# A change to a kernel

A Trainium2 kernel in raw Bass. Each change is traced through the code before it is run; then its result is given, and at the end why.

## The inputs

From the reference program:

~~~python
kernel_name = 'mk_perceiver_d2_seqx_r8_2f6557'
~~~

The reference program's inputs, by name, type and shape:

~~~text
x: float32 [64, 64, 128]
ctx_1024: float32 [64, 128, 128]
mask_1x1xSxS2_ik0: int32 [1, 1, 64, 128]
L0_xattn_Wq: float32 [128, 128]
L0_xattn_bq: float32 [128]
L0_xattn_Wk: float32 [128, 128]
L0_xattn_bk: float32 [128]
L0_attn_conv_w: float32 [3, 128, 4]
L0_attn_conv_b: float32 [3, 128]
L0_attn_wr_w: float32 [3, 128, 128]
L0_attn_wr_b: float32 [3, 128]
L0_attn_wi_w: float32 [3, 128, 128]
L0_attn_wi_b: float32 [3, 128]
L0_attn_log_a: float32 [3, 128]
L0_attn_wo_w: float32 [3, 128, 128]
L0_attn_norm_w: float32 [3, 128]
L0_attn_norm_out_w: float32 [128]
L0_ffn_gate_w: float32 [8, 128]
L0_ffn_w_gate: float32 [8, 512, 128]
L0_ffn_w_up: float32 [8, 512, 128]
L0_ffn_w_down: float32 [8, 128, 512]
L1_xattn_values_weight: float32 [8, 8]
L1_xattn_keys_weight: float32 [8, 8]
L1_xattn_queries_weight: float32 [8, 8]
L1_xattn_fc_weight: float32 [128, 128]
L1_attn_ln_g: float32 [128]
L1_attn_ln_b: float32 [128]
L1_attn_W_in: float32 [512, 128]
L1_attn_b_in: float32 [512]
L1_attn_conv_w: float32 [256, 1, 4]
L1_attn_conv_b: float32 [256]
L1_attn_A: float32 [256, 16]
L1_attn_Bm: float32 [256, 16]
L1_attn_W_c: float32 [256, 256]
L1_attn_b_c: float32 [256]
L1_attn_W_d: float32 [256, 256]
L1_attn_b_d: float32 [256]
L1_attn_log_delta: float32 [256]
L1_attn_W_out: float32 [128, 256]
L1_attn_b_out: float32 [128]
L1_ffn_rn_g: float32 [128]
L1_ffn_rn_b: float32 [128]
L1_ffn_router_w: float32 [8, 128]
L1_ffn_router_b: float32 [8]
L1_ffn_ln_g: float32 [8, 128]
L1_ffn_ln_b: float32 [8, 128]
L1_ffn_w1: float32 [8, 128, 512]
L1_ffn_b1: float32 [8, 512]
L1_ffn_w2: float32 [8, 512, 128]
L1_ffn_b2: float32 [8, 128]
~~~

## The kernel

This version passes the check below. Parts that the changes do not touch are left out, as marked.

~~~python
from contextlib import ExitStack
import numpy as np
import concourse.bass as bass
from concourse import mybir
F32 = mybir.dt.float32
BF16 = mybir.dt.bfloat16
ALU = mybir.AluOpType
ACT = mybir.ActivationFunctionType
AX_X = mybir.AxisListType.X
ds = bass.ds
P = 128
D = 128
B, S, KV = 64, 64, 128
TILES = B * S // P
TPI = 8
BPI = 2 * TPI
N = TPI * P
STEPS = TILES // TPI
HALF = N // 2
# ... lines 20 to 23 left out
HEADS, HD = 16, 8
# ... lines 25 to 48 left out
    def sem(name):
        taken.append(nc.alloc_semaphore(prefix + name))
        return taken[-1]
    return sem
class Steps:
    def __init__(self, eng, sem, j=0, per=0, base=0):
        self.eng, self.sem, self.j, self.per, self.base, self.k = eng, sem, j, per, base, 0
    def done(self, ins):
        self.k += 1
        ins.then_inc(self.sem, 1)
        self.eng.wait_ge(self.sem, self.j * self.per + (self.base + self.k))
    def close(self):
        assert self.k == self.per, (self.k, self.per)
class Chip:
    def __init__(self, nc, ctx):
        self.nc = nc
        def sb(name, shape, dt=F32):
            return ctx.enter_context(nc.sbuf_tensor("c_" + name, shape, dt))
        self.x = sb("x", [P, TILES, D])
        self.xn = sb("xn", [P, TPI, D])
# ... lines 69 to 76 left out
        self.ident = sb("ident", [P, P])
# ... lines 78 to 83 left out
        sb = lambda name, shape: ctx.enter_context(self.nc.sbuf_tensor("c_" + name, shape, F32))
# ... lines 85 to 87 left out
    def weight(self, name, rows=P):
        a, b = AT[name]
        return self.w[0:rows, a:b]
def norm_stats(chip, steps, jn, mv_ready):
    nc = chip.nc
    for t in range(TPI):
        last = nc.vector.bn_stats(chip.stats[:, t, :], chip.x[:, ds(jn * TPI + t, 1), :])
    steps.done(last)
    nc.vector.tensor_copy(chip.spare[:], chip.stats[:, 0, 0:1])
    for t in range(TPI):
        last = nc.vector.bn_aggr(chip.mv[:, t, :], chip.stats[:, t, :])
    last.then_inc(mv_ready, 1)
def norm_rstd(chip, pool, j, mv_ready, pool_steps, rstd_ready):
    nc = chip.nc
    pool.wait_ge(mv_ready, j + 1)
    pool_steps.done(nc.gpsimd.tensor_tensor(chip.ve[:], chip.mv[:, :, 1], chip.eps[:], ALU.add))
    nc.gpsimd.tensor_tensor(chip.rstd[:], chip.ve[:], chip.neghalf[:], ALU.pow).then_inc(rstd_ready, 1)
def norm_rows(chip, dve, jn, j, rstd_ready, xn_ready):
    nc = chip.nc
    dve.wait_ge(rstd_ready, j + 1)
    for t in range(TPI):
        last = nc.vector.tensor_scalar(chip.xn[:, t, :], chip.x[:, ds(jn * TPI + t, 1), :], chip.mv[:, t, 0:1],
                                       chip.rstd[:, t:t + 1], ALU.subtract, ALU.mult)
    last.then_inc(xn_ready, 1)
# ... lines 112 to 117 left out
def stage_load(chip, x_dram, pack_dram, fetch=None):
    nc = chip.nc
    with ExitStack() as ctx:
        sem = semaphores(nc, ctx, "")
        x_in, x_first, w_in = sem("ld_x"), sem("ld_x0"), sem("ld_w")
        made, mv_ready, rstd_ready, xn_ready = sem("ld_made"), sem("ld_mv"), sem("ld_rstd"), sem("ld_xn")
        dve_steps, pool_steps = sem("ld_dve"), sem("ld_pool")
# ... lines 125 to 154 left out
def stage_cross0(chip, ctx_dram, ctxT_dram, fetch):
    nc = chip.nc
    SCALE = 1.0 / 32.0
    with ExitStack() as ctx:
        def sb(name, shape, dt=F32):
            return ctx.enter_context(nc.sbuf_tensor("a_" + name, shape, dt))
        def bank(name, shape):
            return ctx.enter_context(nc.psum_tensor("a_" + name, shape, F32))
        sem = semaphores(nc, ctx, "a_")
        ctx_n = sb("ctx_n", [P, BPI, D])
        ctx_t = sb("ctx_t", [P, BPI * KV])
        xT = sb("xT", [P, N])
        qT = sb("qT", [P, N])
        kT = sb("kT", [P, BPI * KV])
        prob = sb("prob", [P, TPI, KV])
        probT = sb("probT", [P, N])
        top = sb("top", [P, TPI])
        negtop = sb("negtop", [P, TPI])
        total = sb("total", [P, TPI])
        share = sb("share", [P, TPI])
# ... lines 175 to 177 left out
        bank_o = [bank(f"o{u}", [P, 4, D]) for u in range(2)]
        ctxT_in, ctx_in = sem("ctxT_in"), sem("ctx_in")
        xT_ps, xT_sb, q_ps, q_sb, k_ps, k_sb = (sem(n) for n in ("xT_ps", "xT_sb", "q_ps", "q_sb", "k_ps", "k_sb"))
        scores, negtop_ready, prob_sb, probT_ps, probT_sb = (
            sem(n) for n in ("scores", "negtop", "prob_sb", "probT_ps", "probT_sb"))
        o_ps, x_done = sem("o_ps"), sem("x_done")
        mv_ready, rstd_ready, xn_ready = sem("mv"), sem("rstd"), sem("xn")
        dve_steps, pool_steps = sem("dve"), sem("pool")
# ... lines 186 to 290 left out
def stage_recurrence(chip):
    nc = chip.nc
    LOG_A_MIN, LOG_SUM_MIN = float(np.log(1e-7)), -80.0
    with ExitStack() as ctx:
        def sb(name, shape, dt=F32):
            return ctx.enter_context(nc.sbuf_tensor("b_" + name, shape, dt))
        def bank(name, shape):
            return ctx.enter_context(nc.psum_tensor("b_" + name, shape, F32))
        sem = semaphores(nc, ctx, "b_")
# ... lines 300 to 319 left out
        const, rate_e, rate_l, rate_done = sem("const"), sem("rate_e"), sem("rate_l"), sem("rate")
        xT_ps, hT_ready, xc_ready, gates_ps, gates_sb = (sem(n) for n in ("xT_ps", "hT", "xc", "gates_ps", "gates_sb"))
# ... lines 322 to 324 left out
        z_ready, zT_ps = sem("z"), sem("zT_ps")
        mv_ready, rstd_ready, xn_ready = sem("mv"), sem("rstd"), sem("xn")
        dve_steps, pool_steps = sem("dve"), sem("pool")
# ... lines 328 to 363 left out
        def _(act):
# ... lines 365 to 376 left out
            with act.Fori(0, STEPS) as j:
# ... lines 378 to 380 left out
                for l in range(LAYERS):
                    for u in range(2):
# ... lines 383 to 385 left out
                        nc.scalar.activation(g[:, u, :], bank_i[u][:], ACT.Sigmoid,
                                             bias=chip.weight("ib")[:, l:l + 1]).then_inc(gates_sb, 1)
# ... lines 388 to 426 left out
        def _(dve):
# ... lines 428 to 432 left out
            with dve.Fori(0, STEPS) as j:
# ... lines 434 to 474 left out
                jn = (j + 1) % STEPS
# ... lines 476 to 481 left out
                for u in range(2):
                    dve.wait_ge(zT_ps, j * 2 + u + 1)
                    rows = chip.x[:, ds(j * TPI + 4 * u, 4), :]
# ... lines 485 to 487 left out
def stage_experts0(chip):
# ... lines 489 to 491 left out
    M = I0 // P
    TE = TPI * E0
    with ExitStack() as ctx:
        def sb(name, shape, dt=F32):
            return ctx.enter_context(nc.sbuf_tensor("c0_" + name, shape, dt))
        def bank(name, shape):
            return ctx.enter_context(nc.psum_tensor("c0_" + name, shape, F32))
        sem = semaphores(nc, ctx, "c0_")
        xT = sb("xT", [P, N])
# ... lines 501 to 504 left out
        share = sb("share", [P, TPI])
# ... lines 506 to 532 left out
        const, made = sem("const"), sem("made")
        xT_ps, xT_sb, logits, shifted_ready, raised_ready, aff_ready = (
            sem(n) for n in ("xT_ps", "xT_sb", "logits", "shifted_s", "raised_s", "aff_s"))
# ... lines 536 to 538 left out
        selT_ps, selT_sb, y_ps, y_sb, out_ps, x_done = (sem(n) for n in ("selT_ps", "selT_sb", "y_ps", "y_sb", "out_ps", "x_done"))
        mv_ready, rstd_ready, xn_ready = sem("mv"), sem("rstd"), sem("xn")
        dve_steps, pool_steps = sem("dve"), sem("pool")
# ... lines 542 to 544 left out
        def _(pe):
            pe.wait_ge(chip.ffn0_in, 16 * 3)
            with pe.Fori(0, STEPS) as j:
                for u in range(2):
                    for t in range(4):
                        last = nc.tensor.transpose(bank_x[u][:, t * P:(t + 1) * P], chip.xn[:, 4 * u + t, :], chip.ident[:])
                    last.then_inc(xT_ps, 1)
                pe.wait_ge(xT_sb, j * 2 + 2)
# ... lines 553 to 557 left out
                nc.tensor.transpose(bank_x[1][:, 0:P], aff_w[:], chip.ident[:]).then_inc(affT_ps, 1)
                pe.wait_ge(key_ready, j + 1)
                nc.tensor.transpose(bank_x[0][:, 0:P], key_w[:], chip.ident[:]).then_inc(keyT_ps, 1)
                pe.wait_ge(sel_ready, j + 1)
                for q in range(4):
                    for n in range(4):
                        t, half = 4 * (q // 2) + n, slice(64 * (q % 2), 64 * (q % 2) + 64)
# ... lines 565 to 608 left out
                for u in range(2):
# ... lines 610 to 615 left out
                    last.then_inc(out_ps, 1)
                pe.wait_ge(xn_ready, j + 1)
        @block.scalar
        def _(act):
            with act.Fori(0, STEPS) as j:
                for u in range(2):
                    act.wait_ge(xT_ps, j * 2 + u + 1)
                    nc.scalar.activation(xT[:, u * HALF:(u + 1) * HALF], bank_x[u][:], ACT.Identity).then_inc(xT_sb, 1)
                act.wait_ge(shifted_ready, j + 1)
                nc.scalar.activation(raised[:], shifted[:], ACT.Exp).then_inc(raised_ready, 1)
                for q in range(4):
                    act.wait_ge(xe_ps, j * 4 + q + 1)
                    to = xe[:].rearrange("p e (t g) c -> p e t g c", g=2)[:, :, 4 * (q // 2):4 * (q // 2) + 4, q % 2, :]
                    nc.scalar.activation(to.rearrange("p e t c -> p t e c"),
                                         spread[q][:].rearrange("p (t e c) -> p t e c", t=4, e=E0),
                                         ACT.Identity).then_inc(xe_sb, 1)
                for u in range(2):
                    act.wait_ge(selT_ps, j * 2 + u + 1)
                    nc.scalar.activation(selT[:, u * HALF:(u + 1) * HALF], bank_x[u][:], ACT.Identity).then_inc(selT_sb, 1)
                def copy_answers(e):
                    act.wait_ge(yT_ps, j * E0 + e + 1)
                    nc.scalar.activation(yT[:, :, e, :], bank_y[e % 2][:, 0:COLS].rearrange("p (b c) -> p b c", c=CAP),
                                         ACT.Identity).then_inc(yT_sb, 1)
# ... lines 639 to 644 left out
                for q in range(0, 4, 2):
                    act.wait_ge(y_ps, j * 4 + q + 1)
                    nc.scalar.activation(y[:, 4 * q:4 * q + 4, :].rearrange("p b d -> p (b d)"), spread[q][:],
                                         ACT.Identity).then_inc(y_sb, 1)
                    act.wait_ge(y_ps, j * 4 + q + 2)
                    nc.scalar.activation(y[:, 4 * q + 4:4 * q + 8, :].rearrange("p b d -> p (b d)"), spread[q + 1][:],
                                         ACT.Identity).then_inc(y_sb, 1)
        @block.gpsimd
        def _(pool):
            nc.gpsimd.iota(slot_i[:], [[1, CAP]], base=1, channel_multiplier=0).then_inc(made, 1)
            nc.gpsimd.memset(fresh[:], 1.0).then_inc(made, 1)
            nc.gpsimd.memset(aff_w[:], 0.0).then_inc(const, 1)
            nc.gpsimd.memset(key_w[:], 0.0).then_inc(const, 1)
            pool.wait_ge(made, 2)
            nc.gpsimd.tensor_copy(slot[:], slot_i[:]).then_inc(const, 1)
            nc.gpsimd.memset(fresh[:].rearrange("p (b s) -> p b s", s=S)[:, :, 0], 0.0).then_inc(const, 1)
            with pool.Fori(0, STEPS) as j:
                pool.wait_ge(sel_ready, j + 1)
                nc.gpsimd.tensor_tensor(selg[:], sel[:],
                                        aff_w[:, 0:TE].unsqueeze(2).broadcast_to([P, TE, CAP]),
                                        ALU.mult).then_inc(selg_ready, 1)
                norm_rstd(chip, pool, j, mv_ready, Steps(pool, pool_steps, j, 1), rstd_ready)
        @block.vector
        def _(dve):
            dve.wait_ge(const, 4)
            with dve.Fori(0, STEPS) as j:
                steps = Steps(dve, dve_steps, j, 12)
                scores = bank_x[0][:, 0:TE].rearrange("p (t e) -> p t e", e=E0)
                along = lambda ap: ap.unsqueeze(2).broadcast_to([P, TPI, E0])
# ... lines 674 to 677 left out
                steps.done(nc.vector.tensor_reduce(total[:], raised[:], AX_X, ALU.add))
                steps.done(nc.vector.reciprocal(share[:], total[:]))
                nc.vector.tensor_tensor(aff, raised[:], along(share[:]), ALU.mult).then_inc(aff_ready, 1)
# ... lines 681 to 683 left out
                for rnd, left in enumerate((left1, left2)):
                    nc.vector.tensor_copy(chip.spare[:], chip.stats[:, 0, 0:1])
                    for g in range(2):
                        last = nc.vector.max(best[:, rnd, g, :], src[:, g * S:(g + 1) * S])
                    steps.done(last)
                    nc.vector.tensor_copy(chip.spare[:], chip.stats[:, 0, 0:1])
                    for g in range(2):
                        last = nc.vector.match_replace(left[:, g * S:(g + 1) * S], best[:, rnd, g, :],
                                                       src[:, g * S:(g + 1) * S], -1.0)
                    steps.done(last)
                    src = left
                steps.done(nc.vector.tensor_scalar(chosen[:], left2[:], 0.0, None, ALU.is_lt))
                steps.done(nc.vector.tensor_tensor_scan(count[:], fresh[:], chosen[:], 0.0, ALU.mult, ALU.add))
                nc.vector.tensor_tensor(key, count[:], chosen[:], ALU.mult).then_inc(key_ready, 1)
                dve.wait_ge(keyT_ps, j + 1)
                steps.done(nc.vector.tensor_copy(keyT[:], bank_x[0][:, 0:TE]))
                if_free = nc.vector.tensor_tensor(sel[:], keyT[:].unsqueeze(2).broadcast_to([P, TE, CAP]),
                                                  slot[:].unsqueeze(1).broadcast_to([P, TE, CAP]), ALU.is_equal)
                if_free.then_inc(sel_ready, 1)
                jn = (j + 1) % STEPS
                norm_stats(chip, steps, jn, mv_ready)
                for i in range(len(parts)):
                    dve.wait_ge(silu_ready, j * len(parts) + i + 1)
                    nc.vector.tensor_tensor(h[:, i % 2, :], silu[:, i % 2, :], bank_u[i % 2][:], ALU.mult).then_inc(h_ready, 1)
                for u in range(2):
                    dve.wait_ge(out_ps, j * 2 + u + 1)
                    rows = chip.x[:, ds(j * TPI + 4 * u, 4), :]
                    nc.vector.tensor_tensor(rows, bank_y[u][:].rearrange("p (t d) -> p t d", d=D), rows,
                                            ALU.add).then_inc(x_done, 1)
                dve.wait_ge(x_done, j * 2 + 2)
                norm_rows(chip, dve, jn, j, rstd_ready, xn_ready)
                steps.close()
def stage_heads(chip, ctxT_dram, mask_dram, fetch):
# ... lines 717 to 723 stand in the diff
        def sb(name, shape, dt=F32):
            return ctx.enter_context(nc.sbuf_tensor("d_" + name, shape, dt))
        sem = semaphores(nc, ctx, "d_")
        ctx_t = sb("ctx_t", [P, BPI * KV])
        mask_i = sb("mask_i", [P, KV], mybir.dt.int32)
# ... lines 729 to 736 stand in the diff
        top = sb("top", [P, UNITS, UP])
        negtop = sb("negtop", [P, UNITS, UP])
        prob = sb("prob", [P, DEEP, UP, KV])
# ... lines 740 to 753 stand in the diff
        block = ctx.enter_context(nc.Block())
        @block.sync
# ... lines 756 to 800 stand in the diff
                            h = 2 * (UP * g + i)
                            last = nc.tensor.matmul(bank_e[s % DEEP][:, i * KV:(i + 1) * KV],
                                                    qd[:, b, h:h + 2, :].rearrange("p h q -> p (h q)"),
                                                    kT[:, b * KV:(b + 1) * KV], start=False, stop=(i == UP - 1),
                                                    skip_group_check=True)
                        last.then_inc(energy, 1)
                    if DEEP - 1 <= s < UNITS + DEEP - 1:
                        s1 = s - (DEEP - 1)
                        pe.wait_ge(prob_ready, j * UNITS + s1 + 1)
                        for i in range(UP):
                            last = nc.tensor.transpose(bank_t[s1 % 2][:, i * P:(i + 1) * P], prob[:, s1 % DEEP, i, :], chip.ident[:])
                        last.then_inc(probT_ps, 1)
# ... lines 813 to 819 stand in the diff
                            at = (b % 2) * PAIRS * 2 * VW + (UP * g + i) * 2 * VW
                            h = 2 * (UP * g + i)
                            last = nc.tensor.matmul(bank_o[(b // 2) % 2][:, at:at + 2 * VW], probT[:, s2 % 2, i * P:(i + 1) * P],
# ... lines 823 to 950 stand in the diff
    C = CH // P
    with ExitStack() as ctx:
        def sb(name, shape, dt=F32):
            return ctx.enter_context(nc.sbuf_tensor("e_" + name, shape, dt))
        sem = semaphores(nc, ctx, "e_")
        xi = sb("xi", [P, TPI, D])
        stats = sb("stats", [P, TPI, 6])
        mv = sb("mv", [P, TPI, 2])
        ve = sb("ve", [P, TPI])
        rstd = sb("rstd", [P, TPI])
        xT = sb("xT", [P, 2, HALF])
        xp = sb("xp", [P, 2, C, HALF])
        xc = sb("xc", [P, 2, C, HALF])
        gate = sb("gate", [P, 2, C, HALF])
        sd = sb("sd", [P, 2, C, HALF])
        y = sb("y", [P, 2, C, HALF])
        keep = sb("keep", [P, C, HALF])
        fresh = sb("fresh", [P, HALF])
        delta = sb("delta", [P, C])
        ab = sb("ab", [P, C * SN])
        coef = sb("coef", [P, C])
        bias = sb("bias", [P, 4, D])
        bk = [[ctx.enter_context(nc.psum_tensor(f"e_bk{u}{i}", [P, HALF], F32)) for i in range(4)] for u in range(2)]
        const, delta_a, coef_a, bias_in, keep_ready = sem("const"), sem("delta_a"), sem("coef_a"), sem("bias_in"), sem("keep_s")
        xT_ps, xT_sb, xp_ps, xp_sb, gate_ps, gate_sb, xc_ready, xs_ready = (
            sem(n) for n in ("xT_ps", "xT_sb", "xp_ps", "xp_sb", "gate_ps", "gate_sb", "xc_s", "xs_s"))
        cd_ps, sd_ready, y_ready, out_ps, x_done = (sem(n) for n in ("cd_ps", "sd_s", "y_s", "out_ps", "x_done"))
        mv_ready, rstd_ready, xn_ready = sem("mv_s"), sem("rstd_s"), sem("xn_s")
        mv2_ready, rstd2_ready, xi_ready = sem("mv2"), sem("rstd2"), sem("xi_s")
        dve_steps, pool_steps, first_steps = sem("dve"), sem("pool"), sem("first")
        block = ctx.enter_context(nc.Block())
        batches = lambda ap: ap.rearrange("p (b s) -> p b s", s=S)
        def inner_stats(steps):
            for t in range(TPI):
                last = nc.vector.bn_stats(stats[:, t, :], chip.xn[:, t, :])
# ... lines 986 to 990 left out
        def inner_rows():
            for t in range(TPI):
                last = nc.vector.tensor_scalar(xi[:, t, :], chip.xn[:, t, :], mv[:, t, 0:1], rstd[:, t:t + 1],
                                               ALU.subtract, ALU.mult)
            last.then_inc(xi_ready, 1)
        def inner_rstd(pool, steps):
            steps.done(nc.gpsimd.tensor_tensor(ve[:], mv[:, :, 1], chip.eps[:], ALU.add))
            nc.gpsimd.tensor_tensor(rstd[:], ve[:], chip.neghalf[:], ALU.pow).then_inc(rstd2_ready, 1)
        @block.sync
        def _(sp):
            sp.wait_ge(const, 1)
            for t in range(4):
                sp.dma_start(bias[0:1, t, :], b_out_dram).then_inc(bias_in, 16)
        @block.tensor
        def _(pe):
            pe.wait_ge(bias_in, 64)
            with pe.Fori(0, STEPS) as j:
                pe.wait_ge(xi_ready, j + 1)
                for u in range(2):
                    for t in range(4):
                        last = nc.tensor.transpose(bk[u][0][:, t * P:(t + 1) * P], xi[:, 4 * u + t, :], chip.ident[:])
                    last.then_inc(xT_ps, 1)
                for u in range(2):
                    pe.wait_ge(xT_sb, j * 2 + u + 1)
# ... lines 1015 to 1027 left out
                for u in range(2):
# ... lines 1029 to 1036 left out
                    last.then_inc(out_ps, 1)
        @block.scalar
        def _(act):
            nc.scalar.activation(delta[:], chip.weight("log_delta"), ACT.Exp).then_inc(delta_a, 1)
            act.wait_ge(delta_a, 1)
            nc.scalar.activation(delta[:], delta[:], ACT.Ln, bias=1.0).then_inc(delta_a, 1)
            act.wait_ge(delta_a, 2)
            nc.scalar.activation(delta[:], delta[:], ACT.Exp, scale=-1.0).then_inc(delta_a, 1)
            with act.Fori(0, STEPS) as j:
                for u in range(2):
                    act.wait_ge(xT_ps, j * 2 + u + 1)
                    nc.scalar.activation(xT[:, u, :], bk[u][0][:], ACT.Identity, scale=chip.weight("in_g"),
                                         bias=chip.weight("in_b")).then_inc(xT_sb, 1)
                for u in range(2):
                    for c in range(C):
                        act.wait_ge(xp_ps, j * 4 + 2 * u + c + 1)
                        nc.scalar.activation(xp[:, u, c, :], bk[u][1 + c][:], ACT.Identity,
                                             bias=chip.weight("b_in")[:, c:c + 1]).then_inc(xp_sb, 1)
                for u in range(2):
                    for c in range(C):
                        act.wait_ge(gate_ps, j * 4 + 2 * u + c + 1)
                        nc.scalar.activation(gate[:, u, c, :], bk[u][(3 + c) % 4][:], ACT.Sigmoid,
                                             bias=chip.weight("b_in")[:, C + c:C + c + 1]).then_inc(gate_sb, 1)
# ... lines 1060 to 1063 left out
                for u in range(2):
                    act.wait_ge(cd_ps, j * 2 + u + 1)
                    for c in range(C):
                        nc.scalar.activation(sd[:, u, c, :], bk[u][(3 + c) % 4][:], ACT.Sigmoid,
                                             bias=chip.weight("b_d")[:, c:c + 1]).then_inc(sd_ready, 1)
        @block.gpsimd
        def _(pool):
            nc.gpsimd.memset(bias[:], 0.0).then_inc(const, 1)
            nc.gpsimd.memset(fresh[:], 1.0).then_inc(pool_steps, 1)
            pool.wait_ge(pool_steps, 1)
            nc.gpsimd.memset(batches(fresh[:])[:, :, 0], 0.0).then_inc(const, 1)
# ... lines 1075 to 1083 left out
        def _(dve):
            steps = Steps(dve, first_steps)
            dve.wait_ge(delta_a, 3)
            dve.wait_ge(const, 2)
# ... lines 1088 to 1094 left out
            with dve.Fori(0, STEPS) as j:
                steps = Steps(dve, dve_steps, j, 12)
                jn = (j + 1) % STEPS
                rows = chip.x[:, ds(j * TPI, TPI), :]
# ... lines 1099 to 1129 left out
                for u in range(2):
                    dve.wait_ge(out_ps, j * 2 + u + 1)
                    rows = chip.x[:, ds(j * TPI + 4 * u, 4), :]
# ... lines 1133 to 1140 left out
def stage_experts1(chip, router_b_dram, b2_dram):
    nc = chip.nc
    M = I1 // P
    TE = TPI * E1
    BIG = 1e30
    with ExitStack() as ctx:
        def sb(name, shape, dt=F32):
            return ctx.enter_context(nc.sbuf_tensor("f_" + name, shape, dt))
        def bank(name, shape):
            return ctx.enter_context(nc.psum_tensor("f_" + name, shape, F32))
        sem = semaphores(nc, ctx, "f_")
# ... lines 1152 to 1156 left out
        xT = sb("xT", [P, N])
# ... lines 1158 to 1165 left out
        two = sb("two", [P, TPI, 8])
# ... lines 1167 to 1170 left out
        share = sb("share", [P, TPI])
# ... lines 1172 to 1178 left out
        const, bias_in, rn_ready, bias_ps, w1_ready, two_set = (
            sem(n) for n in ("const", "bias_in", "rn_s", "bias_ps", "w1_s", "two_s"))
        xT_ps, xT_sb, logits, diff_ready, raised_ready, comb_ready, combT_ps, combT_sb, b2_ps, b2_done = (
            sem(n) for n in ("xT_ps", "xT_sb", "logits", "diff_s", "raised_s", "comb_s", "combT_ps", "combT_sb", "b2_ps", "b2_done"))
        h_ps, h_ready, y_ps, x_done = (sem(n) for n in ("h_ps", "h_s", "y_ps", "x_done"))
        mv_ready, rstd_ready, xn_ready = sem("mv_s"), sem("rstd_s"), sem("xn_s")
        mv2_ready, rstd2_ready, xi_ready = sem("mv2"), sem("rstd2"), sem("xi_s")
        dve_steps, pool_steps, first_steps = sem("dve"), sem("pool"), sem("first")
# ... lines 1187 to 1267 left out
        def _(act):
            with act.Fori(0, STEPS) as j:
# ... lines 1270 to 1274 left out
                for k, (e, u) in enumerate(units):
# ... lines 1276 to 1278 left out
                    for m in range(M):
                        act.wait_ge(h_ps, j * (U * M) + (k * M + m + 1))
                        nc.scalar.activation(h[:, k % 2, m, :], bank_h[m][:], ACT.Gelu,
                                             bias=b1[:, e * M + m:e * M + m + 1]).then_inc(h_ready, 1)
# ... lines 1283 to 1297 left out
        def _(dve):
# ... lines 1299 to 1313 left out
            with dve.Fori(0, STEPS) as j:
# ... lines 1315 to 1336 left out
                jn = (j + 1) % STEPS
# ... lines 1338 to 1378 left out
        chip = Chip(nc, ctx)
        first = lambda sp: fetch_ffn0(chip, sp, a["ffn0_gate"], a["ffn0_up"], a["ffn0_down"])
# ... lines 1381 to 1401 left out
    rows = lambda a: wide(a.reshape(-1, P, a.shape[-1]))
# ... lines 1403 to 1450 left out
~~~

## The check

Each version is built for the chip and then run in the instruction-level simulator with its race detector on. The run must end, and the outputs must be finite and agree with the reference within bounds. A version can fail by a data race, a semaphore race, a deadlock, NaN or inf, wrong values, a read of memory that it has not written, or a refusal by the build. The simulator fills memory that was never written with NaN and refuses most reads of bytes that still belong to an earlier tile.

## Change 1, to the kernel above

~~~diff
--- before.py
+++ after.py
@@ -717,7 +717,14 @@
     nc = chip.nc
     PAIRS, UP = HEADS // 2, 4
     UNITS = BPI * PAIRS // UP
-    DEEP = 4
+    DEEP = 3
+    HB = BPI // 2
+    HU = UNITS // 2
+    HALVES = 2 * STEPS
+    PREP = {0: ("x", 0), 1: ("k", 0), 2: ("k", 1), 3: ("q", 0), 4: ("v", 0), 5: ("v", 1)}
+    EXTRA = {s: (1, *what) for s, what in PREP.items()}
+    EXTRA |= {HU: (2, "x", 0), HU + 1: (2, "k", 0), HU + 2: (2, "k", 1), HU + 3: (2, "q", 0),
+              HU + 5: (2, "v", 0), HU + 6: (2, "v", 1), HU + 8: (0, "z", 0), HU + 10: (0, "out", 0)}
     VW = HD + 1
     SCALE = float(1.0 / np.sqrt(D))
     with ExitStack() as ctx:
@@ -729,8 +736,8 @@
         mask_add = sb("mask_add", [P, UP, KV], BF16)
         ident_b = sb("ident_b", [P, P], BF16)
         own = sb("own", [P, HEADS])
-        xT = sb("xT", [P, N])
-        qT = sb("qT", [P, N])
+        xT = sb("xT", [P, HALF])
+        qT = sb("qT", [P, HALF])
         qd = sb("qd", [P, BPI, HEADS, S])
         kT = sb("kT", [P, BPI * KV])
         v = sb("v", [P, BPI, HEADS, VW])
@@ -740,14 +747,15 @@
         probT = sb("probT", [P, 2, UP * P])
         share = sb("share", [P, 2, 2, PAIRS])
         z = sb("z", [P, TPI, PAIRS, 2, HD])
-        zT = sb("zT", [P, N])
+        zT = sb("zT", [P, HALF])
         bk = [ctx.enter_context(nc.psum_tensor(f"d_bk{i}", [P, HALF], F32)) for i in range(8)]
-        bank_t, bank_o, bank_e = bk[0:2], bk[2:4], bk[4:8]
+        bank_t, bank_o, bank_e, bank_s = bk[0:2], bk[2:4], bk[4:7], bk[7]
         const, const2, mask_in, mask_ready = sem("const"), sem("const2"), sem("mask_in"), sem("mask")
-        ctx_in, xT_ps, xT_sb, k_ps, k_sb, q_ps, q_sb, v_ps, v_sb = (
-            sem(n) for n in ("ctx_in", "xT_ps", "xT_sb", "k_ps", "k_sb", "q_ps", "q_sb", "v_ps", "v_sb"))
-        qd_pool, qd_dve, energy, negtop_ready, prob_ready, probT_ps, probT_sb, o_ps = (
-            sem(n) for n in ("qd_pool", "qd_dve", "energy", "negtop_s", "prob_s", "probT_ps", "probT_sb", "o_ps"))
+        ctx_in = [sem("ctx_in0"), sem("ctx_in1")]
+        xT_ps, xT_sb, k_ps, k_sb, q_ps, q_sb, v_ps, v_sb = (
+            sem(n) for n in ("xT_ps", "xT_sb", "k_ps", "k_sb", "q_ps", "q_sb", "v_ps", "v_sb"))
+        qd_pool, qd_dve, energy, negtop_ready, prob_ready, probT_ps, probT_sa, probT_sb, o_ps = (
+            sem(n) for n in ("qd_pool", "qd_dve", "energy", "negtop_s", "prob_s", "probT_ps", "probT_sa", "probT_sb", "o_ps"))
         z_ready, zT_ps, zT_sb, out_ps, x_done = (sem(n) for n in ("z_s", "zT_ps", "zT_sb", "out_ps", "x_done"))
         mv_ready, rstd_ready, xn_ready = sem("mv"), sem("rstd"), sem("xn")
         dve_steps, pool_steps = sem("dve"), sem("pool")
@@ -756,45 +764,73 @@
         def _(sp):
             for g in range(2):
                 sp.dma_start(mask_i[64 * g:64 * g + 64, :], mask_dram).then_inc(mask_in, 16)
-            sp.dma_start(ctx_t[:], ctxT_dram[:, 0:BPI * KV]).then_inc(ctx_in, 16)
-            with sp.Fori(1, STEPS) as j:
-                sp.wait_ge(v_ps, j * 4)
-                sp.dma_start(ctx_t[:], ctxT_dram[:, ds(j * (BPI * KV), BPI * KV)]).then_inc(ctx_in, 16)
+            W = HB * KV
+            for u in range(2):
+                sp.dma_start(ctx_t[:, u * W:(u + 1) * W], ctxT_dram[:, u * W:(u + 1) * W]).then_inc(ctx_in[u], 16)
+            with sp.Fori(0, STEPS) as j:
+                for u in range(2):
+                    sp.wait_ge(v_ps, j * 4 + (2 * u + 2))
+                    sp.dma_start(ctx_t[:, u * W:(u + 1) * W],
+                                 ctxT_dram[:, ds((j * 2 + (2 + u)) % HALVES * W, W)]).then_inc(ctx_in[u], 16)
+            for u in range(2):
+                sp.wait_ge(ctx_in[u], 16 * (STEPS + 1))
             fetch(sp)
         @block.tensor
         def _(pe):
+            def extra(j, s, half, what, c):
+                u = half % 2
+                if what == "x":
+                    for t in range(4):
+                        last = nc.tensor.transpose(bank_s[:, t * P:(t + 1) * P], chip.xn[:, 4 * u + t, :], chip.ident[:])
+                    last.then_inc(xT_ps, 1)
+                elif what == "k":
+                    if c == 0:
+                        pe.wait_ge(ctx_in[u], j * 16 + 16 * (half // 2 + 1))
+                        pe.wait_ge(xT_sb, j * 2 + (half + 1))
+                    else:
+                        pe.wait_ge(k_sb, j * 4 + (2 * half + 1))
+                    at = u * HB * KV + c * HALF
+                    nc.tensor.matmul(bank_s[:], chip.weight("k_bd"), ctx_t[:, at:at + HALF], start=True, stop=True).then_inc(k_ps, 1)
+                elif what == "q":
+                    pe.wait_ge(k_sb, j * 4 + (2 * half + 2))
+                    nc.tensor.matmul(bank_s[:], chip.weight("q_bd"), xT[:], start=True, stop=True).then_inc(q_ps, 1)
+                elif what == "v":
+                    if c == 0:
+                        pe.wait_ge(q_sb, j * 2 + (half + 1))
+                    else:
+                        pe.wait_ge(v_sb, j * 4 + (2 * half + 1))
+                    for n in range(4):
+                        b = u * HB + 4 * c + n
+                        last = nc.tensor.matmul(bank_s[:, n * D:(n + 1) * D], ctx_t[:, b * KV:(b + 1) * KV],
+                                                chip.weight("v_bd"), start=True, stop=True)
+                    last.then_inc(v_ps, 1)
+                elif what == "z":
+                    pe.wait_ge(v_sb, j * 4 + 6)
+                    pe.wait_ge(z_ready, j * TPI + 4 * u + 4)
+                    for t in range(4):
+                        last = nc.tensor.transpose(bank_s[:, t * P:(t + 1) * P],
+                                                   z[:, 4 * u + t, :, :, :].rearrange("p a h f -> p (a h f)"), chip.ident[:])
+                    last.then_inc(zT_ps, 1)
+                else:
+                    pe.wait_ge(zT_sb, j * 2 + u + 1)
+                    for t in range(4):
+                        last = nc.tensor.matmul(bank_s[:, t * D:(t + 1) * D], zT[:, t * P:(t + 1) * P],
+                                                chip.weight("fc"), start=True, stop=True)
+                    last.then_inc(out_ps, 1)
             pe.wait_ge(const, 1)
             pe.wait_ge(mask_ready, 2)
+            for s, (what, c) in PREP.items():
+                extra(0, s, 0, what, c)
+            pe.wait_ge(v_sb, 2)
             with pe.Fori(0, STEPS) as j:
-                for u in range(2):
-                    for t in range(4):
-                        last = nc.tensor.transpose(bk[u][:, t * P:(t + 1) * P], chip.xn[:, 4 * u + t, :], chip.ident[:])
-                    last.then_inc(xT_ps, 1)
-                pe.wait_ge(ctx_in, j * 16 + 16)
-                for c in range(4):
-                    nc.tensor.matmul(bk[2 + c][:], chip.weight("k_bd"), ctx_t[:, c * HALF:(c + 1) * HALF],
-                                     start=True, stop=True).then_inc(k_ps, 1)
-                for u in range(2):
-                    pe.wait_ge(xT_sb, j * 2 + u + 1)
-                    nc.tensor.matmul(bk[6 + u][:], chip.weight("q_bd"), xT[:, u * HALF:(u + 1) * HALF],
-                                     start=True, stop=True).then_inc(q_ps, 1)
-                for c in range(4):
-                    if c >= 2:
-                        pe.wait_ge(k_sb, j * 4 + (c - 1))
-                    for n in range(4):
-                        b = 4 * c + n
-                        last = nc.tensor.matmul(bk[c][:, n * D:(n + 1) * D], ctx_t[:, b * KV:(b + 1) * KV],
-                                                chip.weight("v_bd"), start=True, stop=True)
-                    last.then_inc(v_ps, 1)
-                pe.wait_ge(k_sb, j * 4 + 4)
-                pe.wait_ge(v_sb, j * 4 + 4)
-                pe.wait_ge(q_sb, j * 2 + 2)
                 for s in range(UNITS + DEEP):
                     if s < UNITS:
                         b, g = s // 2, s % 2
-                        if s % (UNITS // 2) == 0:
-                            pe.wait_ge(qd_pool, j * 2 + (s // (UNITS // 2) + 1))
-                            pe.wait_ge(qd_dve, j * 2 + (s // (UNITS // 2) + 1))
+                        if s % HU == 0:
+                            u = s // HU
+                            pe.wait_ge(k_sb, j * 4 + (2 * u + 2))
+                            pe.wait_ge(qd_pool, j * 4 + (2 * u + 2))
+                            pe.wait_ge(qd_dve, j * 2 + (u + 1))
                         nc.tensor.matmul(bank_e[s % DEEP][:], ident_b[:], mask_add[:].rearrange("p i k -> p (i k)"),
                                          start=True, stop=False, skip_group_check=True)
                         for i in range(UP):
@@ -813,7 +849,12 @@
                     if s >= DEEP:
                         s2 = s - DEEP
                         b, g = s2 // 2, s2 % 2
-                        pe.wait_ge(probT_sb, j * UNITS + s2 + 1)
+                        if s2 % HU == 0:
+                            pe.wait_ge(v_sb, j * 4 + (2 * (s2 // HU) + 2))
+                        if s2 % 2:
+                            pe.wait_ge(probT_sb, j * HU + s2 // 2 + 1)
+                        else:
+                            pe.wait_ge(probT_sa, j * HU + s2 // 2 + 1)
                         if s2 % 4 == 0 and s2 >= 8:
                             pe.wait_ge(z_ready, j * TPI + (s2 // 4 - 1))
                         for i in range(UP):
@@ -823,128 +864,150 @@
                                                     v[:, b, h:h + 2, :].rearrange("p h f -> p (h f)"), start=True, stop=True)
                         if s2 % 4 == 3:
                             last.then_inc(o_ps, 1)
-                for u in range(2):
-                    pe.wait_ge(z_ready, j * TPI + 4 * u + 4)
-                    for t in range(4):
-                        last = nc.tensor.transpose(bk[4 + u][:, t * P:(t + 1) * P],
-                                                   z[:, 4 * u + t, :, :, :].rearrange("p a h f -> p (a h f)"), chip.ident[:])
-                    last.then_inc(zT_ps, 1)
-                for u in range(2):
-                    pe.wait_ge(zT_sb, j * 2 + u + 1)
-                    for t in range(4):
-                        n = 4 * u + t
-                        last = nc.tensor.matmul(bk[6 + u][:, t * D:(t + 1) * D], zT[:, n * P:(n + 1) * P],
-                                                chip.weight("fc"), start=True, stop=True)
-                    last.then_inc(out_ps, 1)
-                pe.wait_ge(xn_ready, j + 1)
+                    if s in EXTRA:
+                        if s == HU:
+                            pe.wait_ge(xn_ready, j + 1)
+                        extra(j, s, *EXTRA[s])
+                pe.wait_ge(x_done, j * 2 + 1)
+                extra(j, UNITS, 1, "z", 0)
+                extra(j, UNITS, 1, "out", 0)
+                pe.wait_ge(x_done, j * 2 + 2)
         @block.scalar
         def _(act):
+            def extra(j, half, what, c):
+                u = half % 2
+                if what == "x":
+                    act.wait_ge(xT_ps, j * 2 + (half + 1))
+                    nc.scalar.activation(xT[:], bank_s[:], ACT.Identity).then_inc(xT_sb, 1)
+                elif what == "k":
+                    act.wait_ge(k_ps, j * 4 + (2 * half + c + 1))
+                    at = u * HB * KV + c * HALF
+                    nc.scalar.activation(kT[:, at:at + HALF], bank_s[:], ACT.Identity).then_inc(k_sb, 1)
+                elif what == "q":
+                    act.wait_ge(q_ps, j * 2 + (half + 1))
+                    nc.scalar.activation(qT[:], bank_s[:], ACT.Identity, scale=SCALE).then_inc(q_sb, 1)
+                elif what == "v":
+                    act.wait_ge(v_ps, j * 4 + (2 * half + c + 1))
+                    b = u * HB + 4 * c
+                    nc.scalar.activation(v[:, b:b + 4, :, 0:HD].rearrange("p b h f -> p (b h) f"),
+                                         bank_s[:].rearrange("p (a f) -> p a f", f=HD), ACT.Identity).then_inc(v_sb, 1)
+                elif what == "z":
+                    act.wait_ge(zT_ps, j * 2 + u + 1)
+                    nc.scalar.activation(zT[:], bank_s[:], ACT.Identity).then_inc(zT_sb, 1)
+            act.wait_ge(const, 1)
+            for s, (what, c) in PREP.items():
+                extra(0, 0, what, c)
             with act.Fori(0, STEPS) as j:
-                for u in range(2):
-                    act.wait_ge(xT_ps, j * 2 + u + 1)
-                    nc.scalar.activation(xT[:, u * HALF:(u + 1) * HALF], bk[u][:], ACT.Identity).then_inc(xT_sb, 1)
-                for c in range(2):
-                    act.wait_ge(k_ps, j * 4 + c + 1)
-                    nc.scalar.activation(kT[:, c * HALF:(c + 1) * HALF], bk[2 + c][:], ACT.Identity).then_inc(k_sb, 1)
-                for u in range(2):
-                    act.wait_ge(q_ps, j * 2 + u + 1)
-                    nc.scalar.activation(qT[:, u * HALF:(u + 1) * HALF], bk[6 + u][:], ACT.Identity, scale=SCALE).then_inc(q_sb, 1)
-                for c in range(2, 4):
-                    act.wait_ge(k_ps, j * 4 + c + 1)
-                    nc.scalar.activation(kT[:, c * HALF:(c + 1) * HALF], bk[2 + c][:], ACT.Identity).then_inc(k_sb, 1)
-                for s in range(UNITS):
-                    act.wait_ge(negtop_ready, j * UNITS + s + 1)
-                    for i in range(UP):
-                        last = nc.scalar.activation(prob[:, s % DEEP, i, :], bank_e[s % DEEP][:, i * KV:(i + 1) * KV], ACT.Exp,
-                                                    bias=negtop[:, s, i:i + 1])
-                    last.then_inc(prob_ready, 1)
-                for u in range(2):
-                    act.wait_ge(zT_ps, j * 2 + u + 1)
-                    nc.scalar.activation(zT[:, u * HALF:(u + 1) * HALF], bk[4 + u][:], ACT.Identity).then_inc(zT_sb, 1)
+                for s in range(UNITS + DEEP - 1):
+                    if s < UNITS:
+                        act.wait_ge(negtop_ready, j * UNITS + s + 1)
+                        for i in range(UP):
+                            last = nc.scalar.activation(prob[:, s % DEEP, i, :], bank_e[s % DEEP][:, i * KV:(i + 1) * KV], ACT.Exp,
+                                                        bias=negtop[:, s, i:i + 1])
+                        last.then_inc(prob_ready, 1)
+                    s1 = s - (DEEP - 1)
+                    if s1 >= 0 and s1 % 2 == 0:
+                        act.wait_ge(probT_ps, j * UNITS + s1 + 1)
+                        nc.scalar.activation(probT[:, 0, :], bank_t[0][:], ACT.Identity).then_inc(probT_sa, 1)
+                    if s in EXTRA:
+                        extra(j, *EXTRA[s])
+                extra(j, 1, "z", 0)
         def spread_heads(engine, heads, u, done=None):
             for h in heads:
                 rows = slice(32 * (h // 4), 32 * (h // 4) + 32)
-                to = qd[rows, 8 * u:8 * u + 8, h, :]
-                of = qT[rows, u * HALF:(u + 1) * HALF].rearrange("p (b q) -> p b q", q=S)
+                to = qd[rows, HB * u:HB * u + HB, h, :]
+                of = qT[rows, :].rearrange("p (b q) -> p b q", q=S)
                 if engine is nc.gpsimd:
-                    last = engine.tensor_tensor(to, of, own[rows, h:h + 1].unsqueeze(2).broadcast_to([32, 8, S]), ALU.mult)
+                    last = engine.tensor_tensor(to, of, own[rows, h:h + 1].unsqueeze(2).broadcast_to([32, HB, S]), ALU.mult)
                 else:
                     last = engine.tensor_scalar(to, of, own[rows, h:h + 1], None, ALU.mult)
             if done:
                 last.then_inc(done, 1)
+        POOL_HEADS, DVE_HEADS = range(0, 8), range(8, HEADS)
         @block.gpsimd
         def _(pool):
             nc.gpsimd.memset(own[:], 1.0).then_inc(const2, 1)
-            nc.gpsimd.memset(qd[:, 0:8, :, :], 0.0).then_inc(const2, 1)
             nc.gpsimd.memset(v[:], 1.0).then_inc(const2, 1)
-            pool.wait_ge(const2, 3)
+            pool.wait_ge(const2, 2)
             nc.gpsimd.affine_select(out=own[:], in_=own[:], compare_op=ALU.is_ge, fill=0.0, base=0,
                                     pattern=[[-HD, HEADS]], channel_multiplier=1).then_inc(const2, 1)
-            pool.wait_ge(const2, 4)
+            pool.wait_ge(const2, 3)
             nc.gpsimd.affine_select(out=own[:], in_=own[:], compare_op=ALU.is_ge, fill=0.0, base=HD - 1,
                                     pattern=[[HD, HEADS]], channel_multiplier=-1).then_inc(const2, 1)
-            pool.wait_ge(const2, 5)
+            pool.wait_ge(const2, 4)
             nc.gpsimd.tensor_copy(ident_b[:], chip.ident[:]).then_inc(const, 1)
-            pool.wait_ge(mask_ready, 1)
+            pool.wait_ge(mask_ready, 2)
+            pool.wait_ge(q_sb, 1)
+            for n in range(2):
+                spread_heads(nc.gpsimd, POOL_HEADS[4 * n:4 * n + 4], 0, qd_pool)
+                pool.wait_ge(qd_pool, n + 1)
             with pool.Fori(0, STEPS) as j:
-                for u in range(2):
-                    pool.wait_ge(q_sb, j * 2 + u + 1)
-                    spread_heads(nc.gpsimd, range(4), u, qd_pool)
-                norm_rstd(chip, pool, j, mv_ready, Steps(pool, pool_steps, j, 1), rstd_ready)
+                for half in (1, 2):
+                    pool.wait_ge(q_sb, j * 2 + (half + 1))
+                    for n in range(2):
+                        spread_heads(nc.gpsimd, POOL_HEADS[4 * n:4 * n + 4], half % 2, qd_pool)
+                        pool.wait_ge(qd_pool, j * 4 + (2 * half + n + 1))
+                    if half == 1:
+                        norm_rstd(chip, pool, j, mv_ready, Steps(pool, pool_steps, j, 1), rstd_ready)
+                        pool.wait_ge(rstd_ready, j + 1)
         @block.vector
         def _(dve):
-            nc.vector.memset(qd[:, 8:16, :, :], 0.0)
+            nc.vector.memset(qd[:], 0.0)
             dve.wait_ge(mask_in, 32)
             nc.vector.tensor_scalar(mask_add[:, 0, :], mask_i[:], 0.0, -1e20 * SCALE, ALU.is_equal, ALU.mult).then_inc(mask_ready, 1)
             dve.wait_ge(mask_ready, 1)
             nc.vector.tensor_copy(mask_add[:, 1:UP, :], mask_add[:, 0, :].unsqueeze(1).broadcast_to([P, UP - 1, KV])).then_inc(mask_ready, 1)
+            dve.wait_ge(mask_ready, 2)
             dve.wait_ge(const, 1)
+            dve.wait_ge(q_sb, 1)
+            spread_heads(nc.vector, DVE_HEADS, 0, qd_dve)
+            def tile_rows(j, t):
+                dve.wait_ge(o_ps, j * TPI + t + 1)
+                o = bank_o[t % 2][:, 0:2 * PAIRS * 2 * VW].rearrange("p (b a v) -> p b a v", b=2, a=PAIRS)
+                for h in range(2):
+                    rows = slice(64 * h, 64 * h + 64)
+                    last = nc.vector.reciprocal(share[rows, t % 2, :, :], o[rows, :, :, h * VW + HD])
+                steps.done(last)
+                for h in range(2):
+                    rows = slice(64 * h, 64 * h + 64)
+                    for g in range(2):
+                        last = nc.vector.tensor_tensor(
+                            z[64 * g:64 * g + 64, t, :, h, :], o[rows, g, :, h * VW:h * VW + HD],
+                            share[rows, t % 2, g, :].unsqueeze(2).broadcast_to([64, PAIRS, HD]), ALU.mult)
+                last.then_inc(z_ready, 1)
+            def add_rows(j, u):
+                dve.wait_ge(out_ps, j * 2 + u + 1)
+                rows = chip.x[:, ds(j * TPI + 4 * u, 4), :]
+                nc.vector.tensor_tensor(rows, bank_s[:].rearrange("p (t d) -> p t d", d=D), rows, ALU.add).then_inc(x_done, 1)
             with dve.Fori(0, STEPS) as j:
                 steps = Steps(dve, dve_steps, j, UNITS + TPI + 1)
-                dve.wait_ge(q_sb, j * 2 + 1)
-                spread_heads(nc.vector, range(4, HEADS), 0, qd_dve)
-                for c in range(4):
-                    dve.wait_ge(v_ps, j * 4 + c + 1)
-                    nc.vector.tensor_copy(v[:, 4 * c:4 * c + 4, :, 0:HD].rearrange("p b h f -> p (b h) f"),
-                                          bk[c][:].rearrange("p (a f) -> p a f", f=HD)).then_inc(v_sb, 1)
                 jn = (j + 1) % STEPS
                 for s in range(UNITS + DEEP + 1):
-                    if 1 <= s <= 12:
-                        if s == 1:
-                            dve.wait_ge(q_sb, j * 2 + 2)
-                        spread_heads(nc.vector, (3 + s,), 1, qd_dve if s == 12 else None)
                     if s < UNITS:
                         dve.wait_ge(energy, j * UNITS + s + 1)
                         steps.done(nc.vector.tensor_reduce(top[:, s, :], bank_e[s % DEEP][:].rearrange("p (i k) -> p i k", k=KV),
                                                            AX_X, ALU.max))
                         nc.vector.tensor_scalar(negtop[:, s, :], top[:, s, :], -1.0, None, ALU.mult).then_inc(negtop_ready, 1)
-                    if DEEP - 1 <= s < UNITS + DEEP - 1:
-                        s1 = s - (DEEP - 1)
+                    s1 = s - (DEEP - 1)
+                    if 0 <= s1 < UNITS and s1 % 2:
                         dve.wait_ge(probT_ps, j * UNITS + s1 + 1)
-                        nc.vector.tensor_copy(probT[:, s1 % 2, :], bank_t[s1 % 2][:]).then_inc(probT_sb, 1)
+                        nc.vector.tensor_copy(probT[:, 1, :], bank_t[1][:]).then_inc(probT_sb, 1)
+                    for half, first in ((1, 5), (2, HU + 5)):
+                        if first <= s < first + len(DVE_HEADS):
+                            if s == first:
+                                dve.wait_ge(q_sb, j * 2 + (half + 1))
+                            spread_heads(nc.vector, (DVE_HEADS[s - first],), half % 2,
+                                         qd_dve if s == first + len(DVE_HEADS) - 1 else None)
+                    if s == 2:
+                        norm_stats(chip, steps, jn, mv_ready)
+                    if s == 4:
+                        dve.wait_ge(xT_ps, j * 2 + 2)
+                        norm_rows(chip, dve, jn, j, rstd_ready, xn_ready)
+                    if s == HU + 11:
+                        add_rows(j, 0)
                     if s > DEEP and (s - DEEP) % 4 == 0:
-                        t = (s - DEEP) // 4 - 1
-                        dve.wait_ge(o_ps, j * TPI + t + 1)
-                        o = bank_o[t % 2][:, 0:2 * PAIRS * 2 * VW].rearrange("p (b a v) -> p b a v", b=2, a=PAIRS)
-                        for h in range(2):
-                            rows = slice(64 * h, 64 * h + 64)
-                            last = nc.vector.reciprocal(share[rows, t % 2, :, :], o[rows, :, :, h * VW + HD])
-                        steps.done(last)
-                        for h in range(2):
-                            rows = slice(64 * h, 64 * h + 64)
-                            for g in range(2):
-                                last = nc.vector.tensor_tensor(
-                                    z[64 * g:64 * g + 64, t, :, h, :], o[rows, g, :, h * VW:h * VW + HD],
-                                    share[rows, t % 2, g, :].unsqueeze(2).broadcast_to([64, PAIRS, HD]), ALU.mult)
-                        last.then_inc(z_ready, 1)
-                norm_stats(chip, steps, jn, mv_ready)
-                for u in range(2):
-                    dve.wait_ge(out_ps, j * 2 + u + 1)
-                    rows = chip.x[:, ds(j * TPI + 4 * u, 4), :]
-                    nc.vector.tensor_tensor(rows, bk[6 + u][:].rearrange("p (t d) -> p t d", d=D), rows,
-                                            ALU.add).then_inc(x_done, 1)
-                dve.wait_ge(x_done, j * 2 + 2)
-                norm_rows(chip, dve, jn, j, rstd_ready, xn_ready)
+                        tile_rows(j, (s - DEEP) // 4 - 1)
+                add_rows(j, 1)
                 steps.close()
 def stage_ssm(chip, b_out_dram):
     nc = chip.nc
~~~

### Trace

1. The diff in order.
- Constants: DEEP 4→3, giving HB=8, HU=16, UNITS=32, HALVES=8. The PREP and EXTRA tables are new.
- Buffers: xT, qT and zT shrink to [P,512]. Banks become bank_t 0-1, bank_o 2-3, bank_e 4-6 and bank_s 7. `ctx_in` becomes two semaphores, and probT_sa is new.
- SP: half-sized ctx loads, with closing waits.
- - PE: an `extra` helper works through bank_s, with a prologue for half 0 and most of the rest interleaved in the s loop.
- ACT: evacuates bank_s and the even probT slots.
- Pool: heads 0-7 in two chunks, with norm_rstd after half 1.
- DVE: full qd memset, heads 8-15, norm_stats at s=2, norm_rows at s=4, add_rows(j,0) at s=27.

2. SP and ctx_t. v_ps reaches 2 in the prologue, 4j+4 at s=5 and 4j+6 at s=22. SP waits `j * 4 + (2 * u + 2)`. At j=0,u=0 it waits for 2 and loads index 2; at u=1 it waits for 4 and loads index 3. PE's half 2 waits ctx_in[0] ≥ 16j+32, which is the initial 16 plus j+1 reloads; half 1 waits ctx_in[1] ≥ 16j+16. At j=3 the indices are 8%8=0 and 9%8=1, in bounds. The largest v_ps wait is 16 and v_ps ends at 18. Each reload starts only after the earlier fill was waited on by PE, so no two DMAs share a semaphore in flight. The final 16·5 matches five loads each.

3. bank_s: is each write ordered behind the previous reader?
- x→k0: `xT_sb, j * 2 + (half + 1)`.
- k0→k1: k_sb 4j+2·half+1. k1→q: k_sb 4j+2·half+2.
- q→v0: q_sb. v0→v1: v_sb 4j+2·half+1, where half 2 gives 4j+5 = 2+4j+2+1.
- v1 of half 2→z at s=24: v_sb 4j+6. z→out at s=26: zT_sb 2j+1.
- out→z of half 1: x_done 2j+1. The last out→next x: x_done 2j+2.

The gap is v1 of half 1 (s=5) → x of half 2 (s=16), where no v_sb wait is named before s=19. PE has by then waited `prob_ready` for s1=14, an ACT instruction issued well after ACT's v1 copy. The Trainium skill's PSUM page calls the ScalarE queue strict FIFO, so that increment covers the copy. Prologue v1→x at s=0 has `pe.wait_ge(v_sb, 2)`.

4. The DEEP=3 pipeline. Energy s=3 rewrites bank_e[0]; iteration 2 waited prob_ready for unit 0, and that exp follows DVE's reduce through negtop. prob[s%3] is rewritten by ACT after negtop s, hence after energy s, which follows the transposes of s-3 in PE order. The transpose of s1=s-2 rewrites the bank_t slot of unit s-4, whose probT wait was in iteration s-1. probT slot s1%2 was last read for s-4, also in iteration s-1.

The even count is `j * HU + s2 // 2 + 1`: s2=0 needs 1, s2=30 needs 16. ACT makes 16 even copies, at s=2..32, inside range(34). DVE makes 16 odd ones, the last at s=33. PE's last s2 is 31 at s=34. The two new evacuators touch different banks.

5. bank_o and tiles. o_ps for t=0 comes at PE s=6 and DVE reads at s=7; t=7 comes at PE s=34 and DVE s=35, the last of range(36). s2=8 waits z_ready 8j+1 and s2=16 waits 8j+3, produced at DVE s=7 and s=15. Tiles 6 and 7 are released before the next step by z_ready 8j+8 in the closing z.

6. Is there a cycle around DVE's s=4? It waits rstd_ready j+1. Pool gives that after q_sb 2j+2, then mv_ready (DVE s=2). q_sb comes from ACT s=3, needing negtop 3 (DVE s=3, done) and q_ps from PE s=3. PE s=3 needs prob_ready 2, probT_sa (ACT s=2) and k_sb 4j+4 (ACT s=2's extra). ACT s=2 needs probT_ps 1 and k_ps, both from PE s=2. PE k1 at s=2 needs k_sb 4j+3 from ACT s=1. None needs DVE beyond s=3, and DVE's negtop 4 is issued before norm_rows. The chain terminates.

Later joins: PE s=16 needs qd_dve 2j+2 (DVE s=12) and xn_ready (s=4). PE s=24 needs z_ready 8j+4 (DVE s=19). DVE s=27 needs out_ps from PE s=26. At the end, ACT's z, PE's out and DVE's add_rows(j,1) form a straight chain.

7. Heads. qd_pool counts are 2 in the prologue, 4j+4 and 4j+6; PE waits 4j+2 and 4j+4, and Pool's own waits are 4j+3 to 4j+6. qd_dve counts are 1, 2j+2 (s=12) and 2j+3 (s=28), against waits 2j+1 and 2j+2. Can qT be overwritten early? ACT's q at s=3 follows q_ps, and PE passed the s=0 waits on both spreaders first. At s=19 the s=16 waits do the same. Half-2 spreads write qd batches 0-7 after q_ps at s=19, when the energies s<16 are past in PE order.

8. Initialization. DVE's `memset(qd[:], 0.0)` precedes mask_ready 2, which Pool, DVE and PE wait for before writing or reading qd. `own` is complete before const 1 (const2 waits 2, 3 and 4 match the four increments). The memset of v also precedes const 1, and ACT now waits const before writing v. Rows 0-63 go to Pool and 64-127 to DVE, covering all 16 heads. Pool touches SBUF only.

9. kT and v reuse. kT half 0 is rewritten at s=17,18, after energies 0-15. v batches 0-3 are rewritten at s=21, when s2=18; batches 8-15 in step j at s=4,5, before s2=16, which waits v_sb 4j+4. xT and zT are rewritten after newer PE transposes, so the old matmul reads are past.

10. Norms moved early, with `dve.wait_ge(x_done, ...)` removed. Stats at s=2 read step jn of x, which this step does not change. At j=3, jn=0 reads rows added in step 0. The order is carried by PE's x_done 2j+2 wait and the next step's energy wait on DVE. xn is overwritten only after xT_ps 2j+2, counting the prologue and s=0, so tiles 4-7 were already transposed. PE then waits xn_ready j+1 before half 2. mv reaches norm_rows through mv_ready and rstd_ready.

11. DVE steps: 32 reductions + 8 tiles + 1 stats = 41 = UNITS+TPI+1, so `steps.close()` holds. Buffers shrink and banks still total eight. The ACT copy into v merges b and h at stride VW, as the old view did. What `fetch` writes is not printed; it is issued no earlier than the former point.

12. No fault survived. The riskiest access is PE's s=16 transpose into bank_s with no direct v_sb wait; `pe.wait_ge(prob_ready, j * UNITS + s1 + 1)` closes it through ACT's order. Next is the early xn rewrite, closed by `dve.wait_ge(xT_ps, j * 2 + 2)`. The forecast is a pass.

Verdict before the run: it passes the check (chance of passing: 88 in 100).

### Result

The version passed the check.

## Why change 1 passed

A near version failed with a data race:

~~~text
RaceCondition: Serialization hazard (Pool instruction with Q7 core 0 reading SBUF partitions 32-47 then Pool instruction with Q7 core 2 reading SBUF partitions 32-47): the earlier instruction is Pool instruction #94 and engine Pool is only synchronized with Pool instructions through #86 when the current instruction issues; two Q7 cores both reading, or both writing, the same 16 SBUF partitions at the same time can corrupt data and hang the Pool engine (seen on trn2 hardware). Make the Pool engine wait for the earlier instruction's completion before it issues the current one.
Earlier instruction:
[cut]
~~~

From that version to this one:

~~~diff
--- before.py
+++ after.py
@@ -830,5 +830,5 @@
                             u = s // HU
                             pe.wait_ge(k_sb, j * 4 + (2 * u + 2))
-                            pe.wait_ge(qd_pool, j * 2 + (u + 1))
+                            pe.wait_ge(qd_pool, j * 4 + (2 * u + 2))
                             pe.wait_ge(qd_dve, j * 2 + (u + 1))
                         nc.tensor.matmul(bank_e[s % DEEP][:], ident_b[:], mask_add[:].rearrange("p i k -> p (i k)"),
@@ -939,11 +939,16 @@
             pool.wait_ge(mask_ready, 2)
             pool.wait_ge(q_sb, 1)
-            spread_heads(nc.gpsimd, POOL_HEADS, 0, qd_pool)
+            for n in range(2):
+                spread_heads(nc.gpsimd, POOL_HEADS[4 * n:4 * n + 4], 0, qd_pool)
+                pool.wait_ge(qd_pool, n + 1)
             with pool.Fori(0, STEPS) as j:
                 for half in (1, 2):
                     pool.wait_ge(q_sb, j * 2 + (half + 1))
-                    spread_heads(nc.gpsimd, POOL_HEADS, half % 2, qd_pool)
+                    for n in range(2):
+                        spread_heads(nc.gpsimd, POOL_HEADS[4 * n:4 * n + 4], half % 2, qd_pool)
+                        pool.wait_ge(qd_pool, j * 4 + (2 * half + n + 1))
                     if half == 1:
                         norm_rstd(chip, pool, j, mv_ready, Steps(pool, pool_steps, j, 1), rstd_ready)
+                        pool.wait_ge(rstd_ready, j + 1)
         @block.vector
         def _(dve):
~~~

The fragile place is Pool's row blocks. `spread_heads` takes rows `32 * (h // 4)`, so heads 4-7 start at partition 32. Cores are counted from the operand's start, so core 0 serves partitions 32-47 there. `norm_rstd` works on whole tensors from partition 0, where core 2 serves 32-47.

The near version had no Pool completion wait between the eight half-1 spreads and `norm_rstd`. Its message says #94 was outstanding and Pool was synchronized only through #86. The gap of eight equals the eight heads, so the pair is likely head 7's spread and the `ve` add. `mv_ready` comes from DVE's statistics and does not cover those spreads.

Now `pool.wait_ge(qd_pool, j * 4 + (2 * half + n + 1))` with half=1, n=1 waits for 4j+4 before `norm_rstd`. PE's `pe.wait_ge(qd_pool, j * 4 + (2 * u + 2))` follows the doubled count.

In the other direction, `pool.wait_ge(rstd_ready, j + 1)` orders the pow before half 2; the chain through `xn_ready`, PE and `q_sb` also appears to do so (not run without it). The earlier kernel gave Pool only `range(4)`, all at start 0, so its cores always matched.

The deciding rule comes from the message: different Q7 cores must not both read, or both write, the same 16 partitions unsynchronized.

On a chip. No chip run of this version is shown, and a pass in the simulator leaves that open.

The trace in hindsight. The verdict rested on the semaphore and slot recounts of steps 2 to 11, which hold. The trace did not reach the Pool hazard: step 7 checked the `qd_pool` totals (4j+4, 4j+6) and step 8 noted rows 0-63 for Pool, but neither compared the start-32 spreads with the start-0 `norm_rstd`. Step 12 therefore ranked `bank_s` and `xn` as the riskiest accesses and omitted the one the near version broke. The pass supports the `bank_s` order and the early norms. Step 11 left `fetch` open, since its body is not printed; the run raised nothing there.

To carry over. When a change gives Pool operands that start at a partition other than 0, compare each with neighbouring Pool instructions on the same partitions, map cores from each start, and find the Pool completion wait between those whose cores differ.
